# A change to a kernel

A Trainium2 kernel in raw Bass. Each change is traced through the code before it is run; then its result is given, and at the end why.

## The kernel

This version passes the check below.

~~~python
import math
from contextlib import ExitStack
import concourse.bass as bass
from concourse import mybir
ALU = mybir.AluOpType
ACT = mybir.ActivationFunctionType
AX = mybir.AxisListType
F32 = mybir.dt.float32
F32R = mybir.dt.float32r
EPS = 1e-5
def regions(T):
    third = T // 3
    rest = T - 2 * third
    return (0, 0, third), (2 * third, third, rest), (third, third + rest, third)
def moe_lowrank_kernel(nc, xT_d, w_d, cols_d, rows_d, base_d, W2_d, b2_d, out_d):
    D, B, T = xT_d.shape
    NE = w_d.shape[0]
    E = NE - 1
    SHARED = E
    NC = w_d.shape[2] // (2 * D)
    H = NC * 128
    R, QD = b2_d.shape
    Q = QD // D
    REGIONS = regions(T)
    HEAD, PROP = REGIONS[0][2], REGIONS[1][2]
    SPAN = {0: (0, T), 1: (0, HEAD + PROP), 2: (HEAD, T), 3: (0, T), SHARED: (0, T)}
    HALVES = 2
    HB = B // HALVES
    ORDER = (SHARED, 0, 3, 1, 2)
    CHUNKS = HALVES * NE * NC
    LAG = 3
    NZ, NH = 3, 5
    HALF_ROWS = HB * R
    STEP = 128 + HB
    def unit(i):
        u = i // NC
        return u // NE, ORDER[u % NE], i % NC, u
    with ExitStack() as ctx:
        def sb(name, shape, dt=F32):
            return ctx.enter_context(nc.sbuf_tensor(name, shape, dt))
        def pb(name):
            return ctx.enter_context(nc.psum_tensor(name, [128, 512], F32))
        def sem(name):
            return ctx.enter_context(nc.semaphore(name))
        xT = sb("xT", [128, B, T])
        w = sb("w", [128, NE, 2, H])
        cols = sb("cols", [128, cols_d.shape[1]])
        rows = sb("rows", [8, rows_d.shape[1]])
        base = sb("base", [128, 2, 128])
        W2 = sb("W2", [128, R, QD])
        b2 = sb("b2", [2 * HALF_ROWS, QD])
        EB1 = B
        EB2 = EB1 + NE * NC
        BIAS1 = EB2 + NE
        GAMMA, BETA = BIAS1 + 1, BIAS1 + 2
        GW = BETA + 1
        TW = GW + 3 * E
        OWN = TW + 2 * E
        condT = cols[:, 0:B]
        gw = cols[:, GW:TW].rearrange("p (k e) -> p k e", k=3)
        tw = cols[:, TW:OWN]
        own = cols[0:2 * HALF_ROWS, OWN:OWN + HB]
        W1 = cols[:, OWN + HB:OWN + HB + 128]
        cond = rows[:, 0:128]
        gate_b = rows[0:1, 128:128 + E]
        time_b = rows[0:1, 128 + E:128 + 3 * E]
        ident = rows[:, 128 + 3 * E:128 + 3 * E + 8]
        order_mask = rows[:, 136 + 3 * E:136 + 3 * E + 2 * E * E].rearrange("p (e t j) -> p e t j", e=E, t=2)
        down, upT = base[:, 0, :], base[:, 1, :]
        w_hi, w_lo = sb("w_hi", [128, NE, 2, H], F32R), sb("w_lo", [128, NE, 2, H], F32R)
        x_hi, x_lo = sb("x_hi", [128, B, T], F32R), sb("x_lo", [128, B, T], F32R)
        W2_hi, W2_lo = sb("W2_hi", [128, R, QD], F32R), sb("W2_lo", [128, R, QD], F32R)
        wide = sb("wide", [128, R * STEP], F32R)
        h = sb("h", [128, NH, 512])
        h_hi, h_lo = sb("h_hi", [128, NH, 512], F32R), sb("h_lo", [128, NH, 512], F32R)
        acc = sb("acc", [128, B, T])
        mid = sb("mid", [128, B, T])
        oT = sb("oT", [128, B, T])
        ones = sb("ones", [8, 128])
        table_probe = sb("table_probe", [1, 1])
        sums = sb("sums", [128, 3, B])
        joint = sb("joint", [128, 3, B])
        pooled = sb("pooled", [128, 3, B])
        sil = sb("sil", [128, 4, B])
        mod_s = sb("mod_s", [8, 2 * E])
        lg = sb("lg", [8, 7, E])
        sc = sb("sc", [8, 6])
        cmp = sb("cmp", [8, E, 2, E])
        cmpm = sb("cmpm", [8, E, 2, E])
        wdiag = sb("wdiag", [8, B, E])
        wbc = sb("wbc", [128, B, E])
        br = sb("br", [128, 5, B])
        powers = sb("powers", [128, 1 + B + E])
        stats = sb("stats", [8, 6])
        mv = sb("mv", [8, 4])
        cn = sb("cn", [8, 128])
        cT = sb("cT", [128, B])
        hc = sb("hc", [128, B])
        part = sb("part", [2 * HALF_ROWS, QD])
        lr = sb("lr", [2 * HALF_ROWS, Q, D])
        spread = sb("spread", [2 * HALF_ROWS, 2, HB, D])
        WM = sb("WM", [128, B, 128])
        WO = sb("WO", [128, B, 128])
        half_neg, inv_e, base_e = powers[0:8, 0:1], powers[:, 1:1 + B], powers[0:8, 1 + B:1 + B + E]
        Z = [pb(f"Z{i}") for i in range(NZ)]
        Y = [pb(f"Y{i}") for i in range(2)]
        S = [pb(f"S{i}") for i in range(3)]
        x_in = [sem(f"x_in{i}") for i in range(HALVES)]
        w_in = [sem(f"w_in{k}") for k in range(2 * NE)]
        cols_in = sem("cols_in")
        rows_in = sem("rows_in")
        base_in = sem("base_in")
        W2_in = [sem(f"W2_in{c}") for c in range(2)]
        b2_in = sem("b2_in")
        out_done = sem("out_done")
        consts_ok = sem("consts_ok")
        rstd_ok = sem("rstd_ok")
        w_lo_pool = sem("w_lo_pool")
        W2_lo_ok = sem("W2_lo_ok")
        spread_ok = sem("spread_ok")
        cnT_ok = sem("cnT_ok")
        hpre_ok = sem("hpre_ok")
        logit_ok = sem("logit_ok")
        wbc_ok = sem("wbc_ok")
        adapt_ok = sem("adapt_ok")
        merge_ok = sem("merge_ok")
        z_ok = sem("z_ok")
        y_ok = sem("y_ok")
        mid_ok = sem("mid_ok")
        o_ok = sem("o_ok")
        exp_sil = sem("exp_sil")
        probed = sem("probed")
        x0_hi = sem("x0_hi")
        hc_ok = sem("hc_ok")
        exp_ok = sem("exp_ok")
        h_ok = sem("h_ok")
        hi_ok = sem("hi_ok")
        midg_ok = sem("midg_ok")
        ln_step = sem("ln_step")
        cn_ok = sem("cn_ok")
        cT_ok = sem("cT_ok")
        x1_hi = sem("x1_hi")
        x1_lo = sem("x1_lo")
        x_lo_ok = sem("x_lo_ok")
        w_hi_ok = sem("w_hi_ok")
        w_hi_act = sem("w_hi_act")
        w_lo_ok = sem("w_lo_ok")
        W2_hi_ok = sem("W2_hi_ok")
        pool_step = sem("pool_step")
        sil_step = sem("sil_step")
        gate_step = sem("gate_step")
        nmax_ok = sem("nmax_ok")
        shifted_ok = sem("shifted_ok")
        logits_read = sem("logits_read")
        wdiag_ok = sem("wdiag_ok")
        wbc_copied = sem("wbc_copied")
        br_step = sem("br_step")
        xb_ok = sem("xb_ok")
        wide_ok = sem("wide_ok")
        part_ok = sem("part_ok")
        lr_ok = sem("lr_ok")
        merged = sem("merged")
        lo_ok = sem("lo_ok")
        acc_ok = sem("acc_ok")
        acc_early = sem("acc_early")
        o_copied = sem("o_copied")
        ACT_HI = 2
        DVE_LO = 1
        def w_part(tile, k):
            return tile[:, ORDER[k // 2], k % 2, :]
        def wait_hi(eng, k):
            if k < ACT_HI:
                eng.wait_ge(w_hi_act, k + 1)
            else:
                eng.wait_ge(w_hi_ok, k - ACT_HI + 1)
        def wait_split(eng, k):
            if k < DVE_LO:
                eng.wait_ge(w_lo_ok, k + 1)
            else:
                eng.wait_ge(w_lo_pool, k - DVE_LO + 1)
        def half(hf):
            return slice(hf * HB, (hf + 1) * HB)
        PIECES = ((0, HB), (HB, HB + HB // 2), (HB + HB // 2, B))
        MID_BANK = (S[0], S[1], Z[0])
        OUT_BANK = (S[2], Z[1], Z[2])
        block = ctx.enter_context(nc.Block())
        @block.sync
        def _(sp):
            def load_w(k):
                e, f = ORDER[k // 2], k % 2
                sp.dma_start(w[:, e, f, :], w_d[e, :, f * H:(f + 1) * H]).then_inc(w_in[k], 16)
            sp.dma_start(rows[:], rows_d).then_inc(rows_in, 16)
            sp.dma_start(xT[:, half(0), :], xT_d[:, half(0), :]).then_inc(x_in[0], 16)
            load_w(0)
            sp.dma_start(cols[:], cols_d).then_inc(cols_in, 16)
            load_w(1)
            sp.dma_start(xT[:, half(1), :], xT_d[:, half(1), :]).then_inc(x_in[1], 16)
            for k in range(2, 2 * NE):
                load_w(k)
            for c in range(2):
                rs = slice(c * R // 2, (c + 1) * R // 2)
                sp.dma_start(W2[:, rs, :], W2_d[:, rs, :]).then_inc(W2_in[c], 16)
            sp.dma_start(base[:], base_d).then_inc(base_in, 16)
            for hf in range(HALVES):
                sp.dma_start(b2[hf * HALF_ROWS:(hf + 1) * HALF_ROWS, :],
                             b2_d.unsqueeze(1).broadcast_to([R, HB, QD])).then_inc(b2_in, 16)
            for n, (b0, b1) in enumerate(PIECES):
                sp.wait_ge(o_copied, n + 1)
                sp.dma_start(out_d[:, b0:b1, :], oT[:, b0:b1, :]).then_inc(out_done, 16)
            sp.wait_ge(out_done, 16 * len(PIECES))
        @block.gpsimd
        def _(pool):
            pool.memset(wide[:].bitcast(F32), 0.0).then_inc(consts_ok, 1)
            pool.memset(half_neg, -0.5).then_inc(consts_ok, 1)
            pool.memset(inv_e, math.exp(-1)).then_inc(consts_ok, 1)
            pool.memset(base_e, math.e).then_inc(consts_ok, 1)
            pool.memset(ones[:], 1.0).then_inc(consts_ok, 1)
            pool.wait_ge(ln_step, 3)
            pool.wait_ge(consts_ok, 4)
            pool.tensor_tensor(mv[:, 3:4], mv[:, 2:3], half_neg, ALU.pow).then_inc(rstd_ok, 1)
            pool.wait_ge(cols_in, 16)
            pool.tensor_tensor(sil[:, 0, :], inv_e, condT, ALU.pow).then_inc(exp_sil, 1)
            def weight_lo(k):
                wait_hi(pool, k)
                pool.tensor_tensor(w_part(w_lo, k), w_part(w, k), w_part(w_hi, k).bitcast(F32),
                                   ALU.subtract).then_inc(w_lo_pool, 1)
            def add_bias(hf, src):
                xs = half(hf)
                for g, (_, p0, n) in enumerate(REGIONS):
                    pool.tensor_tensor(acc[:, xs, p0:p0 + n], src[:, xs, p0:p0 + n],
                                       br[:, g, xs].unsqueeze(2).broadcast_to([128, HB, n]),
                                       ALU.add).then_inc(xb_ok, 1)
            for k in range(DVE_LO, 4):
                weight_lo(k)
            pool.wait_ge(shifted_ok, 1)
            pool.tensor_tensor(lg[:, 2, :], base_e, lg[:, 0, :], ALU.pow).then_inc(exp_ok, 1)
            weight_lo(4)
            weight_lo(5)
            for k in range(6, 2 * NE):
                weight_lo(k)
            pool.wait_ge(x1_hi, 1)
            pool.tensor_tensor(x_lo[:, half(1), :], xT[:, half(1), :], x_hi[:, half(1), :].bitcast(F32),
                               ALU.subtract).then_inc(x1_lo, 1)
            for r in range(R):
                pool.wait_ge(W2_hi_ok, r + 1)
                pool.tensor_tensor(W2_lo[:, r, :], W2[:, r, :], W2_hi[:, r, :].bitcast(F32),
                                   ALU.subtract).then_inc(W2_lo_ok, 1)
            pool.wait_ge(br_step, 5)
            add_bias(1, xT)
            pool.wait_ge(lr_ok, 1)
            for k, q in ((0, 3), (1, 0)):
                pool.tensor_tensor(spread[:, k], lr[:, q, :].unsqueeze(1).broadcast_to([2 * HALF_ROWS, HB, D]),
                                   own.unsqueeze(2).broadcast_to([2 * HALF_ROWS, HB, D]),
                                   ALU.mult).then_inc(spread_ok, 1)
            pool.wait_ge(acc_ok, NE)
            add_bias(0, acc)
        @block.scalar
        def _(act):
            act.wait_ge(consts_ok, 5)
            nc.scalar.activation(table_probe[:], ones[0:1, 0:1], ACT.Gelu).then_inc(probed, 1)
            act.wait_ge(x_in[0], 16)
            nc.scalar.activation(x_hi[:, half(0), :], xT[:, half(0), :], ACT.Copy).then_inc(x0_hi, 1)
            act.wait_ge(w_in[0], 16)
            nc.scalar.activation(w_part(w_hi, 0), w_part(w, 0), ACT.Copy).then_inc(w_hi_act, 1)
            act.wait_ge(w_in[1], 16)
            nc.scalar.activation(w_part(w_hi, 1), w_part(w, 1), ACT.Copy).then_inc(w_hi_act, 1)
            act.wait_ge(cols_in, 16)
            act.wait_ge(hpre_ok, 1)
            nc.scalar.activation(hc[:], S[2][:, 0:B], ACT.Gelu, bias=cols[:, BIAS1:BIAS1 + 1]).then_inc(hc_ok, 1)
            def gelu(i):
                _, e, c, _ = unit(i)
                lo, hi = SPAN[e]
                n = HB * (hi - lo)
                act.wait_ge(z_ok, i + 1)
                if i >= NH:
                    act.wait_ge(lo_ok, i - NH + 1)
                b = EB1 + e * NC + c
                nc.scalar.activation(h[:, i % NH, 0:n], Z[i % NZ][:, 0:n], ACT.Gelu_apprx_tanh,
                                     bias=cols[:, b:b + 1]).then_inc(h_ok, 1)
            def hidden_hi(i):
                _, e, _, _ = unit(i)
                lo, hi = SPAN[e]
                n = HB * (hi - lo)
                act.wait_ge(h_ok, i + 1)
                if i >= NH:
                    act.wait_ge(y_ok, i - NH + 1)
                nc.scalar.activation(h_hi[:, i % NH, 0:n], h[:, i % NH, 0:n], ACT.Copy).then_inc(hi_ok, 1)
            for i in range(CHUNKS + 1):
                if i < CHUNKS:
                    gelu(i)
                if i >= 1:
                    hidden_hi(i - 1)
            for n, (b0, b1) in enumerate(PIECES):
                act.wait_ge(mid_ok, n + 1)
                nc.scalar.activation(mid[:, b0:b1, :].rearrange("p b t -> p (b t)"),
                                     MID_BANK[n][:, 0:(b1 - b0) * T], ACT.Gelu).then_inc(midg_ok, 1)
        @block.tensor
        def _(pe):
            def warm_up(products):
                pe.wait_ge(consts_ok, 1)
                for _ in range(products):
                    pe.matmul(Y[0][:], wide[:, 0:128], wide[:, 0:512], start=True, stop=True)
            def cond_turned():
                pe.wait_ge(rows_in, 16)
                pe.wait_ge(cn_ok, 1)
                pe.transpose(S[1][:, 0:B], cn[:], ident).then_inc(cnT_ok, 1)
            def cond_hidden():
                pe.wait_ge(cols_in, 16)
                pe.wait_ge(cT_ok, 1)
                pe.matmul(S[2][:, 0:B], W1, cT[:], start=True, stop=True).then_inc(hpre_ok, 1)
            def z_product(i):
                hf, e, c, _ = unit(i)
                lo, hi = SPAN[e]
                n = hi - lo
                if c == 0 and i > 0:
                    wait_split(pe, 2 * ORDER.index(e))
                    pe.wait_ge((x_lo_ok, x1_lo)[hf], 1)
                if i >= NZ:
                    pe.wait_ge(h_ok, i - NZ + 1)
                o = Z[i % NZ][:, 0:HB * n].rearrange("p (b t) -> p b t", b=HB)
                xs = half(hf)
                ws = slice(c * 128, (c + 1) * 128)
                if i == 0:
                    pe.wait_ge(x0_hi, 1)
                    wait_hi(pe, 0)
                pe.matmul(o, w_hi[:, e, 0, ws], x_hi[:, xs, lo:hi], start=True, stop=False)
                if i == 0:
                    pe.wait_ge(x_lo_ok, 1)
                pe.matmul(o, w_hi[:, e, 0, ws], x_lo[:, xs, lo:hi], start=False, stop=False)
                if i == 0:
                    wait_split(pe, 0)
                pe.matmul(o, w_lo[:, e, 0, ws], x_hi[:, xs, lo:hi], start=False, stop=True).then_inc(z_ok, 1)
            def y_product(i):
                _, e, c, u = unit(i)
                lo, hi = SPAN[e]
                n = HB * (hi - lo)
                if c == 0:
                    wait_split(pe, 2 * ORDER.index(e) + 1)
                    if u >= 2:
                        pe.wait_ge(acc_ok, u - 1)
                pe.wait_ge(lo_ok, i + 1)
                o = Y[u % 2][:, 0:n]
                s = i % NH
                ws = slice(c * 128, (c + 1) * 128)
                pe.matmul(o, w_hi[:, e, 1, ws], h_hi[:, s, 0:n], start=(c == 0), stop=False)
                pe.matmul(o, w_lo[:, e, 1, ws], h_hi[:, s, 0:n], start=False, stop=False)
                pe.matmul(o, w_hi[:, e, 1, ws], h_lo[:, s, 0:n], start=False, stop=(c == NC - 1)).then_inc(y_ok, 1)
            def logits():
                pe.wait_ge(consts_ok, 5)
                pe.wait_ge(sil_step, 3)
                pe.matmul(S[0][0:8, 8:8 + 2 * E], sil[:, 3, :], tw, start=True, stop=False)
                pe.matmul(S[0][0:8, 8:8 + 2 * E], ones[0:1, 0:8], time_b, start=False, stop=True)
                pe.wait_ge(pool_step, 7)
                for k in range(3):
                    pe.matmul(S[0][0:8, 0:E], pooled[:, k, :], gw[:, k, :], start=(k == 0), stop=False)
                pe.matmul(S[0][0:8, 0:E], ones[0:1, 0:8], gate_b, start=False, stop=True).then_inc(logit_ok, 1)
            def spread_weights():
                pe.wait_ge(wdiag_ok, 1)
                pe.matmul(S[1][:, 0:B * E], ones[:], wdiag[:].rearrange("p b e -> p (b e)"),
                          start=True, stop=True).then_inc(wbc_ok, 1)
            def adaptive(r0, r1):
                pe.wait_ge(wide_ok, 2)
                pe.wait_ge(logits_read, 1)
                for r in range(r0, r1):
                    pe.wait_ge(W2_lo_ok, r + 1)
                    ws = wide[:, r * 128:(r + 1) * 128]
                    pe.matmul(S[0][:], ws, W2_hi[:, r, :], start=(r == 0), stop=False)
                    mm = pe.matmul(S[0][:], ws, W2_lo[:, r, :], start=False, stop=(r == R - 1))
                if r1 == R:
                    mm.then_inc(adapt_ok, 1)
            def merge(m):
                hf, kind = m % 2, m // 2
                rr = slice(hf * HALF_ROWS, (hf + 1) * HALF_ROWS)
                pe.wait_ge(spread_ok, kind + 1)
                if m == 0:
                    pe.wait_ge(wbc_copied, 1)
                elif m == 1:
                    pe.wait_ge(hc_ok, 1)
                else:
                    pe.wait_ge(merged, m - 1)
                pe.matmul(S[1 + m % 2][:], lr[rr, 2 - kind, :], spread[rr, kind].rearrange("p b n -> p (b n)"),
                          start=True, stop=True).then_inc(merge_ok, 1)
            def mid_product(n):
                b0, b1 = PIECES[n]
                if n == 0:
                    pe.wait_ge(xb_ok, 6)
                    pe.wait_ge(lr_ok, 1)
                    pe.wait_ge(merged, 2)
                elif n == 1:
                    pe.wait_ge(acc_early, 1)
                    pe.wait_ge(merged, 3)
                else:
                    pe.wait_ge(acc_ok, HALVES * NE)
                for b in range(b0, b1):
                    j = b - b0
                    mm = pe.matmul(MID_BANK[n][:, j * T:(j + 1) * T], WM[:, b, :], acc[:, b, :], start=True, stop=True)
                mm.then_inc(mid_ok, 1)
            def out_product(n):
                b0, b1 = PIECES[n]
                pe.wait_ge(midg_ok, n + 1)
                pe.wait_ge(merged, 4)
                for b in range(b0, b1):
                    j = b - b0
                    mm = pe.matmul(OUT_BANK[n][:, j * T:(j + 1) * T], WO[:, b, :], mid[:, b, :], start=True, stop=True)
                mm.then_inc(o_ok, 1)
            side = {3: [logits], 9: [spread_weights],
                    28: [lambda: merge(0)], 29: [lambda: merge(1)], 32: [lambda: merge(2)], 33: [lambda: merge(3)],
                    35: [lambda: mid_product(0)]}
            for r in range(R):
                side[15 + r] = [lambda r=r: adaptive(r, r + 1)]
            warm_up(6)
            cond_turned()
            warm_up(2)
            cond_hidden()
            for i in range(CHUNKS + LAG):
                if i < CHUNKS:
                    z_product(i)
                for job in side.get(i, []):
                    job()
                if i >= LAG:
                    y_product(i - LAG)
            out_product(0)
            mid_product(1)
            mid_product(2)
            out_product(1)
            out_product(2)
        @block.vector
        def _(dve):
            def weight_hi(k):
                dve.wait_ge(w_in[k], 16)
                nc.vector.tensor_copy(w_part(w_hi, k), w_part(w, k)).then_inc(w_hi_ok, 1)
            def weight_lo(k):
                wait_hi(dve, k)
                nc.vector.tensor_tensor(w_part(w_lo, k), w_part(w, k), w_part(w_hi, k).bitcast(F32),
                                        ALU.subtract).then_inc(w_lo_ok, 1)
            def x_lo_part(hf):
                xs = half(hf)
                dve.wait_ge(x0_hi, 1)
                nc.vector.tensor_tensor(x_lo[:, xs, :], xT[:, xs, :], x_hi[:, xs, :].bitcast(F32),
                                        ALU.subtract).then_inc(x_lo_ok, 1)
            def x1_hi_part():
                dve.wait_ge(x_in[1], 16)
                nc.vector.tensor_copy(x_hi[:, half(1), :], xT[:, half(1), :]).then_inc(x1_hi, 1)
            def adaptive_hi(r):
                dve.wait_ge(W2_in[r // (R // 2)], 16)
                nc.vector.tensor_copy(W2_hi[:, r, :], W2[:, r, :]).then_inc(W2_hi_ok, 1)
            def layer_norm():
                dve.wait_ge(rows_in, 16)
                nc.vector.bn_stats(stats[:], cond).then_inc(ln_step, 1)
                dve.wait_ge(ln_step, 1)
                nc.vector.bn_aggr(mv[:, 0:2], stats[:]).then_inc(ln_step, 1)
                dve.wait_ge(ln_step, 2)
                nc.vector.tensor_scalar(mv[:, 2:3], mv[:, 1:2], EPS, None, ALU.add).then_inc(ln_step, 1)
            def normed():
                dve.wait_ge(rstd_ok, 1)
                nc.vector.tensor_scalar(cn[:], cond, mv[:, 0:1], mv[:, 3:4], ALU.subtract, ALU.mult).then_inc(cn_ok, 1)
            def affine_cond():
                dve.wait_ge(cols_in, 16)
                dve.wait_ge(cnT_ok, 1)
                nc.vector.tensor_scalar(cT[:], S[1][:, 0:B], cols[:, GAMMA:GAMMA + 1], cols[:, BETA:BETA + 1],
                                        ALU.mult, ALU.add).then_inc(cT_ok, 1)
            def silu():
                dve.wait_ge(exp_sil, 1)
                nc.vector.tensor_scalar(sil[:, 1, :], sil[:, 0, :], 1.0, None, ALU.add).then_inc(sil_step, 1)
                dve.wait_ge(sil_step, 1)
                nc.vector.reciprocal(sil[:, 2, :], sil[:, 1, :]).then_inc(sil_step, 1)
                dve.wait_ge(sil_step, 2)
                nc.vector.tensor_tensor(sil[:, 3, :], sil[:, 2, :], condT, ALU.mult).then_inc(sil_step, 1)
            def pool_tokens():
                dve.wait_ge(x_in[0], 16)
                dve.wait_ge(x_in[1], 16)
                for g, (_, p0, n) in enumerate(REGIONS):
                    nc.vector.tensor_reduce(sums[:, g, :], xT[:, :, p0:p0 + n], AX.X, ALU.add).then_inc(pool_step, 1)
                dve.wait_ge(pool_step, 3)
                nc.vector.tensor_tensor(joint[:, 1:3, :], sums[:, 0:3:2, :],
                                        sums[:, 1, :].unsqueeze(1).broadcast_to([128, 2, B]),
                                        ALU.add).then_inc(pool_step, 1)
                dve.wait_ge(pool_step, 4)
                nc.vector.tensor_tensor(joint[:, 0, :], joint[:, 1, :], sums[:, 2, :], ALU.add).then_inc(pool_step, 1)
                nc.vector.tensor_scalar(pooled[:, 1:3, :], joint[:, 1:3, :], 1.0 / (HEAD + PROP), None,
                                        ALU.mult).then_inc(pool_step, 1)
                dve.wait_ge(pool_step, 6)
                nc.vector.tensor_scalar(pooled[:, 0, :], joint[:, 0, :], 1.0 / T, None, ALU.mult).then_inc(pool_step, 1)
            def gate_logits():
                dve.wait_ge(logit_ok, 1)
                nc.vector.tensor_copy(mod_s[:], S[0][0:8, 8:8 + 2 * E]).then_inc(gate_step, 1)
                dve.wait_ge(gate_step, 1)
                nc.vector.scalar_tensor_tensor(out=lg[:, 0, :], in0=mod_s[:, 0:E], scalar=1.0, in1=S[0][0:8, 0:E],
                                               op0=ALU.add, op1=ALU.mult).then_inc(logits_read, 1)
                dve.wait_ge(logits_read, 1)
                nc.vector.tensor_tensor(lg[:, 1, :], lg[:, 0, :], mod_s[:, E:2 * E], ALU.add).then_inc(gate_step, 1)
                dve.wait_ge(gate_step, 2)
                nc.vector.tensor_reduce(sc[:, 0:1], lg[:, 1, :], AX.X, ALU.max, negate=True).then_inc(nmax_ok, 1)
                dve.wait_ge(nmax_ok, 1)
                nc.vector.tensor_scalar(lg[:, 0, :], lg[:, 1, :], sc[:, 0:1], None, ALU.add).then_inc(shifted_ok, 1)
            def gate_softmax():
                dve.wait_ge(exp_ok, 1)
                nc.vector.tensor_reduce(sc[:, 1:2], lg[:, 2, :], AX.X, ALU.add).then_inc(gate_step, 1)
                dve.wait_ge(gate_step, 3)
                nc.vector.reciprocal(sc[:, 2:3], sc[:, 1:2]).then_inc(gate_step, 1)
                dve.wait_ge(gate_step, 4)
                nc.vector.tensor_scalar(lg[:, 3, :], lg[:, 2, :], sc[:, 2:3], None, ALU.mult).then_inc(gate_step, 1)
            def gate_largest():
                dve.wait_ge(gate_step, 5)
                p_j = lg[:, 3, :].unsqueeze(1).broadcast_to([8, E, E])
                p_e = lg[:, 3, :].unsqueeze(2).broadcast_to([8, E, E])
                nc.vector.tensor_tensor(cmp[:, :, 0, :], p_j, p_e, ALU.is_ge).then_inc(gate_step, 1)
                nc.vector.tensor_tensor(cmp[:, :, 1, :], p_j, p_e, ALU.is_gt).then_inc(gate_step, 1)
                dve.wait_ge(gate_step, 7)
                nc.vector.tensor_tensor(cmpm[:], cmp[:], order_mask, ALU.mult).then_inc(gate_step, 1)
                dve.wait_ge(gate_step, 8)
                nc.vector.tensor_reduce(lg[:, 4, :], cmpm[:].rearrange("p e t j -> p e (t j)"), AX.X,
                                        ALU.add).then_inc(gate_step, 1)
                dve.wait_ge(gate_step, 9)
                nc.vector.scalar_tensor_tensor(out=lg[:, 5, :], in0=lg[:, 4, :], scalar=1.5, in1=lg[:, 3, :],
                                               op0=ALU.is_lt, op1=ALU.mult,
                                               accum_out=sc[:, 3:4]).then_inc(gate_step, 1)
            def gate_weights():
                dve.wait_ge(gate_step, 10)
                nc.vector.tensor_scalar(sc[:, 4:5], sc[:, 3:4], 1e-8, None, ALU.add).then_inc(gate_step, 1)
                dve.wait_ge(gate_step, 11)
                nc.vector.reciprocal(sc[:, 5:6], sc[:, 4:5]).then_inc(gate_step, 1)
                dve.wait_ge(gate_step, 12)
                nc.vector.tensor_scalar(lg[:, 6, :], lg[:, 5, :], sc[:, 5:6], None, ALU.mult).then_inc(gate_step, 1)
                dve.wait_ge(gate_step, 13)
                nc.vector.tensor_tensor(wdiag[:], lg[:, 6, :].unsqueeze(1).broadcast_to([8, B, E]),
                                        ident.unsqueeze(2).broadcast_to([8, B, E]), ALU.mult).then_inc(wdiag_ok, 1)
            def copy_weights():
                dve.wait_ge(wbc_ok, 1)
                nc.vector.tensor_copy(wbc[:].rearrange("p b e -> p (b e)"), S[1][:, 0:B * E]).then_inc(wbc_copied, 1)
            def region_bias():
                def weight(e):
                    return wbc[:, :, e]
                def bias(e):
                    return cols[:, EB2 + e:EB2 + e + 1]
                dve.wait_ge(wbc_copied, 1)
                nc.vector.tensor_scalar(br[:, 3, :], weight(0), bias(0), bias(SHARED), ALU.mult,
                                        ALU.add).then_inc(br_step, 1)
                dve.wait_ge(br_step, 1)
                nc.vector.scalar_tensor_tensor(out=br[:, 4, :], in0=weight(3), scalar=bias(3), in1=br[:, 3, :],
                                               op0=ALU.mult, op1=ALU.add).then_inc(br_step, 1)
                dve.wait_ge(br_step, 2)
                nc.vector.scalar_tensor_tensor(out=br[:, 0, :], in0=weight(1), scalar=bias(1), in1=br[:, 4, :],
                                               op0=ALU.mult, op1=ALU.add).then_inc(br_step, 1)
                nc.vector.scalar_tensor_tensor(out=br[:, 2, :], in0=weight(2), scalar=bias(2), in1=br[:, 4, :],
                                               op0=ALU.mult, op1=ALU.add).then_inc(br_step, 1)
                dve.wait_ge(br_step, 4)
                nc.vector.scalar_tensor_tensor(out=br[:, 1, :], in0=weight(2), scalar=bias(2), in1=br[:, 0, :],
                                               op0=ALU.mult, op1=ALU.add).then_inc(br_step, 1)
            def hidden_lo(i):
                _, e, _, _ = unit(i)
                lo, hi = SPAN[e]
                n = HB * (hi - lo)
                s = i % NH
                dve.wait_ge(hi_ok, i + 1)
                if i >= NH:
                    dve.wait_ge(y_ok, i - NH + 1)
                nc.vector.tensor_tensor(h_lo[:, s, 0:n], h[:, s, 0:n], h_hi[:, s, 0:n].bitcast(F32),
                                        ALU.subtract).then_inc(lo_ok, 1)
            def accumulate(u, batches=range(HB)):
                hf, e = u // NE, ORDER[u % NE]
                lo, hi = SPAN[e]
                n = hi - lo
                dve.wait_ge(y_ok, NC * (u + 1))
                y = Y[u % 2]
                if e == SHARED:
                    src = xT
                    if hf == 1:
                        dve.wait_ge(xb_ok, 3)
                        src = acc
                    nc.vector.tensor_tensor(acc[:, half(hf), :].rearrange("p b t -> p (b t)"), y[:],
                                            src[:, half(hf), :].rearrange("p b t -> p (b t)"),
                                            ALU.add).then_inc(acc_ok, 1)
                    return
                dve.wait_ge(acc_ok, u)
                dve.wait_ge(wbc_copied, 1)
                for j in batches:
                    b = hf * HB + j
                    ins = nc.vector.scalar_tensor_tensor(
                        out=acc[:, b, lo:hi], in0=y[:, j * n:(j + 1) * n], scalar=wbc[:, b, e:e + 1],
                        in1=acc[:, b, lo:hi], op0=ALU.mult, op1=ALU.add)
                    if u == HALVES * NE - 1 and b == PIECES[1][1] - 1:
                        ins.then_inc(acc_early, 1)
                if j == HB - 1:
                    ins.then_inc(acc_ok, 1)
            def widen():
                dve.wait_ge(hc_ok, 1)
                dve.wait_ge(consts_ok, 1)
                v = wide[:].rearrange("p (r k) -> p r k", k=STEP)
                def place(part):
                    return v[:, :, 64 * part:64 * part + 64].rearrange("p r (h s) -> p r h s", h=HALVES)[:, :, :, 0:HB]
                src = hc[:].rearrange("p (h j) -> p h j", h=HALVES).unsqueeze(1).broadcast_to([128, R, HALVES, HB])
                nc.vector.tensor_copy(place(0), src).then_inc(wide_ok, 1)
                dve.wait_ge(wide_ok, 1)
                nc.vector.tensor_tensor(place(1), src, place(0).bitcast(F32), ALU.subtract).then_inc(wide_ok, 1)
            def adaptive_part():
                dve.wait_ge(adapt_ok, 1)
                dve.wait_ge(b2_in, 32)
                nc.vector.tensor_tensor(part[:], S[0][64:128, :], b2[:], ALU.add).then_inc(part_ok, 1)
            def adaptive_biased():
                dve.wait_ge(part_ok, 1)
                nc.vector.tensor_tensor(lr[:].rearrange("p q d -> p (q d)"), S[0][0:64, :], part[:],
                                        ALU.add).then_inc(lr_ok, 1)
            def merge_out(m):
                hf, kind = m % 2, m // 2
                dst, fixed = ((WM, down), (WO, upT))[kind]
                dve.wait_ge(base_in, 16)
                dve.wait_ge(merge_ok, m + 1)
                nc.vector.tensor_tensor(dst[:, half(hf), :], S[1 + m % 2][:].rearrange("p (b n) -> p b n", b=HB),
                                        fixed.unsqueeze(1).broadcast_to([128, HB, 128]), ALU.add).then_inc(merged, 1)
            def result(n):
                b0, b1 = PIECES[n]
                dve.wait_ge(o_ok, n + 1)
                nc.vector.scalar_tensor_tensor(
                    out=oT[:, b0:b1, :].rearrange("p b t -> p (b t)"),
                    in0=acc[:, b0:b1, :].rearrange("p b t -> p (b t)"), scalar=2.0,
                    in1=OUT_BANK[n][:, 0:(b1 - b0) * T], op0=ALU.mult, op1=ALU.add).then_inc(o_copied, 1)
            layer_norm()
            normed()
            x_lo_part(0)
            affine_cond()
            weight_lo(0)
            silu()
            weight_hi(2)
            pool_tokens()
            weight_hi(3)
            side = {0: [lambda: weight_hi(4)], 1: [gate_logits], 2: [lambda: weight_hi(5)],
                    3: [gate_softmax, lambda: weight_hi(6)], 4: [gate_largest], 5: [gate_weights],
                    6: [lambda: weight_hi(7)], 7: [lambda: weight_hi(8), lambda: weight_hi(9)],
                    8: [x1_hi_part], 9: [widen], 10: [copy_weights],
                    20: [region_bias], 23: [adaptive_part], 24: [adaptive_biased],
                    28: [lambda: merge_out(0)], 29: [lambda: merge_out(1)],
                    32: [lambda: merge_out(2)], 33: [lambda: merge_out(3)]}
            for r, i in enumerate((9, 11, 12, 13, 14, 16, 16, 17)):
                side.setdefault(i, []).append(lambda r=r: adaptive_hi(r))
            for u in range(HALVES * NE - 1):
                i = NC * (u + 1) - 1 + LAG
                if u % NE == 0:
                    side.setdefault(i, []).append(lambda u=u: accumulate(u))
                elif u == HALVES * NE - 2:
                    side.setdefault(i + 1, []).append(lambda u=u: accumulate(u))
                else:
                    side.setdefault(i, []).append(lambda u=u: accumulate(u, range(HB // 2)))
                    side.setdefault(i + 1, []).insert(0, lambda u=u: accumulate(u, range(HB // 2, HB)))
            for i in range(CHUNKS):
                hidden_lo(i)
                for job in side.get(i, []):
                    job()
            accumulate(HALVES * NE - 1)
            for n in range(len(PIECES)):
                result(n)
def kernel(x, cond_1024, L0_cond_gate_w, L0_cond_gate_b, L0_cond_time_w, L0_cond_time_b, L0_cond_ew1, L0_cond_eb1,
           L0_cond_ew2, L0_cond_eb2, L0_cond_sw1, L0_cond_sb1, L0_cond_sw2, L0_cond_sb2, L1_cond_base_up,
           L1_cond_base_down, L1_cond_ln_gamma, L1_cond_ln_beta, L1_cond_W1, L1_cond_bias1, L1_cond_W2,
           L1_cond_bias2):
    import numpy as np
    import concourse.bacc as bacc
    from concourse import mybir as _mybir
    from concourse.bass_utils import run_bass_kernel_spmd
    x = np.asarray(x)
    B, T, D = x.shape
    E, _, H = L0_cond_ew1.shape
    Q = 4
    R = L1_cond_W2.shape[1] // (Q * D)
    f = x.dtype
    spans = [slice(t0, t0 + n) for t0, _, n in regions(T)]
    xT = np.transpose(x, (2, 0, 1))
    xT = np.concatenate([xT[:, :, s] for s in spans], axis=2)
    first = np.concatenate([L0_cond_ew1, np.asarray(L0_cond_sw1)[None]])
    second = np.concatenate([L0_cond_ew2, np.asarray(L0_cond_sw2)[None]])
    second = second.reshape(E + 1, H // 128, 128, D).transpose(0, 2, 1, 3).reshape(E + 1, 128, H * D // 128)
    w = np.concatenate([first, second], axis=2)
    eb1 = np.concatenate([L0_cond_eb1, np.asarray(L0_cond_sb1)[None]]).reshape(-1, 128).T
    eb2 = np.concatenate([L0_cond_eb2, np.asarray(L0_cond_sb2)[None]]).T
    three = np.stack([L1_cond_bias1, L1_cond_ln_gamma, L1_cond_ln_beta], axis=1)
    gw = np.asarray(L0_cond_gate_w).reshape(3, D, E).transpose(1, 0, 2).reshape(D, 3 * E)
    hb = B // 2
    own = np.zeros((128, hb), f)
    for p in range(2 * hb * R):
        own[p, p % hb] = 1
    cols = np.concatenate([np.asarray(cond_1024).T, eb1, eb2, three, gw, L0_cond_time_w, own, L1_cond_W1], axis=1)
    order = np.zeros((8, E, 2, E), f)
    for e in range(E):
        order[:, e, 0, :e] = 1
        order[:, e, 1, e + 1:] = 1
    biases = np.zeros((8, 3 * E), f)
    biases[0, :E] = L0_cond_gate_b
    biases[0, E:] = L0_cond_time_b
    rows = np.concatenate([cond_1024, biases, np.eye(8, dtype=f), order.reshape(8, -1)], axis=1)
    base = np.stack([L1_cond_base_down, np.asarray(L1_cond_base_up).T], axis=1)
    W2 = np.asarray(L1_cond_W2).reshape(128, Q * D, R).transpose(0, 2, 1)
    b2 = np.asarray(L1_cond_bias2).reshape(Q * D, R).T
    nc = bacc.Bacc("TRN2", target_bir_lowering=False, num_devices=1)
    arrays, args = {}, []
    for name, a in (("xT", xT), ("w", w), ("cols", cols), ("rows", rows), ("base", base), ("W2", W2), ("b2", b2)):
        arrays[f"in_{name}"] = np.ascontiguousarray(a)
        args.append(nc.dram_tensor(f"in_{name}", a.shape, _mybir.dt.from_np(a.dtype), kind="ExternalInput").ap())
    out = nc.dram_tensor("out_0", xT.shape, _mybir.dt.from_np(f), kind="ExternalOutput").ap()
    moe_lowrank_kernel(nc, *args, out)
    r = run_bass_kernel_spmd(nc, [arrays], core_ids=[0])
    oT = r.results[0]["out_0"]
    back = np.concatenate([oT[:, :, p0:p0 + n] for _, p0, n in sorted(regions(T))], axis=2)
    return np.ascontiguousarray(np.transpose(back, (1, 2, 0)))
~~~

## The check

Each version is built for the chip and then run in the instruction-level simulator with its race detector on. The run must end, and the outputs must be finite and agree with the reference within bounds. A version can fail by a data race, a semaphore race, a deadlock, NaN or inf, wrong values, a read of memory that it has not written, or a refusal by the build. The simulator fills memory that was never written with NaN and refuses most reads of bytes that still belong to an earlier tile. The race detector takes semaphore waits and drains, with what follows from them, as order. Queue order serves between TensorE's matmuls and transposes, except in the row-tile case below; on another engine it does not order a compute instruction's write after an earlier compute instruction's read, whatever the distance. It also counts as data races, when nothing orders them, two engines on one PSUM bank and 32-partition quadrant, reads included; two matmuls from different row tiles of one tiling mode into one bank and quadrant; and two Pool instructions in which different Q7 cores both read or both write the same 16 partitions, the cores being counted from each operand's start partition. A wait on an engine's compute instruction covers its earlier compute instructions. Most reads of SBUF or PSUM bytes last written under another tensor's name are refused, padding included.

## Change 1, to the kernel above

~~~diff
--- before.py
+++ after.py
@@ -164,15 +164,15 @@
         acc_ok = sem("acc_ok")
         acc_early = sem("acc_early")
         o_copied = sem("o_copied")
-        ACT_HI = 2
+        ACT_HI = (0, 1, 5, 7, 9)
         DVE_LO = 1
         def w_part(tile, k):
             return tile[:, ORDER[k // 2], k % 2, :]
         def wait_hi(eng, k):
-            if k < ACT_HI:
-                eng.wait_ge(w_hi_act, k + 1)
+            if k in ACT_HI:
+                eng.wait_ge(w_hi_act, ACT_HI.index(k) + 1)
             else:
-                eng.wait_ge(w_hi_ok, k - ACT_HI + 1)
+                eng.wait_ge(w_hi_ok, k - sum(j < k for j in ACT_HI) + 1)
         def wait_split(eng, k):
             if k < DVE_LO:
                 eng.wait_ge(w_lo_ok, k + 1)
@@ -256,14 +256,15 @@
             add_bias(0, acc)
         @block.scalar
         def _(act):
+            def weight_hi(k):
+                act.wait_ge(w_in[k], 16)
+                nc.scalar.activation(w_part(w_hi, k), w_part(w, k), ACT.Copy).then_inc(w_hi_act, 1)
             act.wait_ge(consts_ok, 5)
             nc.scalar.activation(table_probe[:], ones[0:1, 0:1], ACT.Gelu).then_inc(probed, 1)
             act.wait_ge(x_in[0], 16)
             nc.scalar.activation(x_hi[:, half(0), :], xT[:, half(0), :], ACT.Copy).then_inc(x0_hi, 1)
-            act.wait_ge(w_in[0], 16)
-            nc.scalar.activation(w_part(w_hi, 0), w_part(w, 0), ACT.Copy).then_inc(w_hi_act, 1)
-            act.wait_ge(w_in[1], 16)
-            nc.scalar.activation(w_part(w_hi, 1), w_part(w, 1), ACT.Copy).then_inc(w_hi_act, 1)
+            weight_hi(0)
+            weight_hi(1)
             act.wait_ge(cols_in, 16)
             act.wait_ge(hpre_ok, 1)
             nc.scalar.activation(hc[:], S[2][:, 0:B], ACT.Gelu, bias=cols[:, BIAS1:BIAS1 + 1]).then_inc(hc_ok, 1)
@@ -285,11 +286,16 @@
                 if i >= NH:
                     act.wait_ge(y_ok, i - NH + 1)
                 nc.scalar.activation(h_hi[:, i % NH, 0:n], h[:, i % NH, 0:n], ACT.Copy).then_inc(hi_ok, 1)
-            for i in range(CHUNKS + 1):
-                if i < CHUNKS:
-                    gelu(i)
-                if i >= 1:
-                    hidden_hi(i - 1)
+            weight_at = {3: 5, 6: 7, 8: 9}
+            gelu(0)
+            hidden_hi(0)
+            gelu(1)
+            for i in range(2, CHUNKS):
+                gelu(i)
+                hidden_hi(i - 1)
+                if i in weight_at:
+                    weight_hi(weight_at[i])
+            hidden_hi(CHUNKS - 1)
             for n, (b0, b1) in enumerate(PIECES):
                 act.wait_ge(mid_ok, n + 1)
                 nc.scalar.activation(mid[:, b0:b1, :].rearrange("p b t -> p (b t)"),
@@ -403,7 +409,7 @@
                     j = b - b0
                     mm = pe.matmul(OUT_BANK[n][:, j * T:(j + 1) * T], WO[:, b, :], mid[:, b, :], start=True, stop=True)
                 mm.then_inc(o_ok, 1)
-            side = {3: [logits], 9: [spread_weights],
+            side = {4: [logits], 9: [spread_weights],
                     28: [lambda: merge(0)], 29: [lambda: merge(1)], 32: [lambda: merge(2)], 33: [lambda: merge(3)],
                     35: [lambda: mid_product(0)]}
             for r in range(R):
@@ -466,62 +472,74 @@
                 nc.vector.reciprocal(sil[:, 2, :], sil[:, 1, :]).then_inc(sil_step, 1)
                 dve.wait_ge(sil_step, 2)
                 nc.vector.tensor_tensor(sil[:, 3, :], sil[:, 2, :], condT, ALU.mult).then_inc(sil_step, 1)
-            def pool_tokens():
+            def sum_tokens():
                 dve.wait_ge(x_in[0], 16)
                 dve.wait_ge(x_in[1], 16)
                 for g, (_, p0, n) in enumerate(REGIONS):
                     nc.vector.tensor_reduce(sums[:, g, :], xT[:, :, p0:p0 + n], AX.X, ALU.add).then_inc(pool_step, 1)
+            def pool_tokens():
                 dve.wait_ge(pool_step, 3)
                 nc.vector.tensor_tensor(joint[:, 1:3, :], sums[:, 0:3:2, :],
                                         sums[:, 1, :].unsqueeze(1).broadcast_to([128, 2, B]),
                                         ALU.add).then_inc(pool_step, 1)
+            def pool_all():
                 dve.wait_ge(pool_step, 4)
                 nc.vector.tensor_tensor(joint[:, 0, :], joint[:, 1, :], sums[:, 2, :], ALU.add).then_inc(pool_step, 1)
                 nc.vector.tensor_scalar(pooled[:, 1:3, :], joint[:, 1:3, :], 1.0 / (HEAD + PROP), None,
                                         ALU.mult).then_inc(pool_step, 1)
+            def pool_mean():
                 dve.wait_ge(pool_step, 6)
                 nc.vector.tensor_scalar(pooled[:, 0, :], joint[:, 0, :], 1.0 / T, None, ALU.mult).then_inc(pool_step, 1)
-            def gate_logits():
+            def gate_scaled():
                 dve.wait_ge(logit_ok, 1)
                 nc.vector.tensor_copy(mod_s[:], S[0][0:8, 8:8 + 2 * E]).then_inc(gate_step, 1)
                 dve.wait_ge(gate_step, 1)
                 nc.vector.scalar_tensor_tensor(out=lg[:, 0, :], in0=mod_s[:, 0:E], scalar=1.0, in1=S[0][0:8, 0:E],
                                                op0=ALU.add, op1=ALU.mult).then_inc(logits_read, 1)
+            def gate_shifted():
                 dve.wait_ge(logits_read, 1)
                 nc.vector.tensor_tensor(lg[:, 1, :], lg[:, 0, :], mod_s[:, E:2 * E], ALU.add).then_inc(gate_step, 1)
+            def gate_max():
                 dve.wait_ge(gate_step, 2)
                 nc.vector.tensor_reduce(sc[:, 0:1], lg[:, 1, :], AX.X, ALU.max, negate=True).then_inc(nmax_ok, 1)
                 dve.wait_ge(nmax_ok, 1)
                 nc.vector.tensor_scalar(lg[:, 0, :], lg[:, 1, :], sc[:, 0:1], None, ALU.add).then_inc(shifted_ok, 1)
-            def gate_softmax():
+            def gate_exp_sum():
                 dve.wait_ge(exp_ok, 1)
                 nc.vector.tensor_reduce(sc[:, 1:2], lg[:, 2, :], AX.X, ALU.add).then_inc(gate_step, 1)
+            def gate_softmax():
                 dve.wait_ge(gate_step, 3)
                 nc.vector.reciprocal(sc[:, 2:3], sc[:, 1:2]).then_inc(gate_step, 1)
                 dve.wait_ge(gate_step, 4)
                 nc.vector.tensor_scalar(lg[:, 3, :], lg[:, 2, :], sc[:, 2:3], None, ALU.mult).then_inc(gate_step, 1)
-            def gate_largest():
+            def gate_compare():
                 dve.wait_ge(gate_step, 5)
                 p_j = lg[:, 3, :].unsqueeze(1).broadcast_to([8, E, E])
                 p_e = lg[:, 3, :].unsqueeze(2).broadcast_to([8, E, E])
                 nc.vector.tensor_tensor(cmp[:, :, 0, :], p_j, p_e, ALU.is_ge).then_inc(gate_step, 1)
                 nc.vector.tensor_tensor(cmp[:, :, 1, :], p_j, p_e, ALU.is_gt).then_inc(gate_step, 1)
+            def gate_order():
                 dve.wait_ge(gate_step, 7)
                 nc.vector.tensor_tensor(cmpm[:], cmp[:], order_mask, ALU.mult).then_inc(gate_step, 1)
+            def gate_rank():
                 dve.wait_ge(gate_step, 8)
                 nc.vector.tensor_reduce(lg[:, 4, :], cmpm[:].rearrange("p e t j -> p e (t j)"), AX.X,
                                         ALU.add).then_inc(gate_step, 1)
+            def gate_largest():
                 dve.wait_ge(gate_step, 9)
                 nc.vector.scalar_tensor_tensor(out=lg[:, 5, :], in0=lg[:, 4, :], scalar=1.5, in1=lg[:, 3, :],
                                                op0=ALU.is_lt, op1=ALU.mult,
                                                accum_out=sc[:, 3:4]).then_inc(gate_step, 1)
-            def gate_weights():
+            def gate_norm():
                 dve.wait_ge(gate_step, 10)
                 nc.vector.tensor_scalar(sc[:, 4:5], sc[:, 3:4], 1e-8, None, ALU.add).then_inc(gate_step, 1)
+            def gate_inverse():
                 dve.wait_ge(gate_step, 11)
                 nc.vector.reciprocal(sc[:, 5:6], sc[:, 4:5]).then_inc(gate_step, 1)
+            def gate_weights():
                 dve.wait_ge(gate_step, 12)
                 nc.vector.tensor_scalar(lg[:, 6, :], lg[:, 5, :], sc[:, 5:6], None, ALU.mult).then_inc(gate_step, 1)
+            def gate_blocks():
                 dve.wait_ge(gate_step, 13)
                 nc.vector.tensor_tensor(wdiag[:], lg[:, 6, :].unsqueeze(1).broadcast_to([8, B, E]),
                                         ident.unsqueeze(2).broadcast_to([8, B, E]), ALU.mult).then_inc(wdiag_ok, 1)
@@ -620,14 +638,14 @@
             x_lo_part(0)
             affine_cond()
             weight_lo(0)
-            silu()
+            sum_tokens()
             weight_hi(2)
             pool_tokens()
-            weight_hi(3)
-            side = {0: [lambda: weight_hi(4)], 1: [gate_logits], 2: [lambda: weight_hi(5)],
-                    3: [gate_softmax, lambda: weight_hi(6)], 4: [gate_largest], 5: [gate_weights],
-                    6: [lambda: weight_hi(7)], 7: [lambda: weight_hi(8), lambda: weight_hi(9)],
-                    8: [x1_hi_part], 9: [widen], 10: [copy_weights],
+            silu()
+            side = {0: [lambda: weight_hi(3), pool_all], 1: [pool_mean, lambda: weight_hi(4)],
+                    2: [gate_scaled, lambda: weight_hi(6), gate_shifted], 3: [gate_max, lambda: weight_hi(8)],
+                    4: [gate_exp_sum], 5: [gate_softmax], 6: [gate_compare], 7: [gate_order, x1_hi_part, gate_rank],
+                    8: [gate_largest, widen, gate_norm], 9: [gate_inverse], 10: [gate_weights], 11: [copy_weights],
                     20: [region_bias], 23: [adaptive_part], 24: [adaptive_biased],
                     28: [lambda: merge_out(0)], 29: [lambda: merge_out(1)],
                     32: [lambda: merge_out(2)], 33: [lambda: merge_out(3)]}
~~~

### Trace

1. The diff, in order.
 - `ACT_HI` becomes `(0, 1, 5, 7, 9)`, and `wait_hi` recomputes its thresholds on `w_hi_act` and `w_hi_ok`.
 - The scalar block gets `weight_hi(k)`, used for k = 0 and 1 as before.
 - The scalar loop is rewritten: gelu(0), hidden_hi(0), gelu(1), then gelu(i), hidden_hi(i-1), with weights 5, 7, 9 after i = 3, 6, 8.
 - The tensor block moves `logits` from side 3 to side 4. `spread_weights` stays at 9.
 - The vector helpers are cut into smaller ones: `sum_tokens`, `pool_tokens`, `pool_all`, `pool_mean`, `gate_scaled` up to `gate_weights` and `gate_blocks`.
 - The vector prologue is reordered and its `side` table refilled for trips 0 to 11.

2. Sizes. `Y[u % 2]` is read whole (512) for HB*T columns. The side tables and slices (`S[0][64:128, :]` against 2*HALF_ROWS rows) fit B = 8, HB = 4, R = 8, T = 128. With side entries up to 35 and ten units, NC = 4 and CHUNKS = 40. REGIONS have widths 42, 44, 42.

3. Does `wait_hi` still name the right increment? ACT emits 0, 1, 5, 7, 9, giving `w_hi_act` values 1 to 5, and `index(k) + 1` returns those. The vector engine emits 2 (prologue), 3 (trip 0), 4 (trip 1), 6 (trip 2), 8 (trip 3). The formula gives k=2: 2-2+1 = 1, k=3: 2, k=4: 3, k=6: 6-3+1 = 4, k=8: 8-4+1 = 5. The mapping is exact, and every weight part is written once. `w_part(w_hi, k)` is read by Pool only after that count, and by the tensor engine after the lo split, which follows from it.

4. Does the new scalar order stall the first trips? gelu(2) needs `z_ok` 3, and z(0) to z(2) have no `h_ok` wait. hidden_hi(1) follows gelu(2). z(3) needs `h_ok` 1 and z(4) needs `h_ok` 2 plus `w_lo_pool` 2, that is weight_lo(2), fed by weight_hi(2) in the vector prologue. The three inserted ACT copies wait only on `w_in`. These trips run.

5. Does `logits` at tensor trip 4 get its operands? It waits `sil_step` 3 (prologue) and `pool_step` 7. The increments are 3 in `sum_tokens`, 1 in `pool_tokens`, 2 in `pool_all` (vector trip 0), 1 in `pool_mean` (trip 1). Vector trip 1 begins with hidden_lo(1), needing `hi_ok` 2, which needs gelu(2) and z(2), all before tensor trip 4. `pool_all` waits 4 for `joint[:, 1:3]`, and `pool_mean` waits 6, covering `joint[:, 0]`. `pooled` is complete at 7. No stall or race there.

6. Gate chain start. `gate_scaled` at vector trip 2 follows hidden_lo(2), which needs gelu(3) and z(3), then `logit_ok`. The tensor engine reaches logits after z(4). `gate_shifted` leaves `gate_step` 2; `gate_max` at trip 3 waits for it before rewriting `lg[:, 0, :]`, so the earlier read is ordered. `shifted_ok` frees Pool, whose exp gives `exp_ok` for `gate_exp_sum` at trip 4. Pool then makes weight_lo(4), so z(8) finds `w_lo_pool` 4. Trip 8 of the tensor engine is reachable.

7. Middle trips. The vector engine's hidden_lo(i) waits `hi_ok` i+1. ACT issues hidden_hi(i) only after gelu(i+1), which waits `z_ok` i+2, that is z(i+1). So vector trip i cannot pass its first line until the tensor engine has done z(i+1). For i = 5: z(6) comes after y(2) in tensor trip 5, needing `lo_ok` 3, so it holds. For i = 8: z(9) is needed. It is issued at the top of tensor trip 9, before that trip's side job, so it holds, and vector trip 8 runs `gate_largest, widen, gate_norm`, leaving `gate_step` 11.

8. Tensor trip 9. After z(9) the side job is `spread_weights`, with `pe.wait_ge(wdiag_ok, 1)`. Who increments `wdiag_ok`? Only the instruction in `gate_blocks`. The new vector table holds 8: `[gate_largest, widen, gate_norm]`, 9: `[gate_inverse]`, 10: `[gate_weights]`, 11: `[copy_weights]`. The name `gate_blocks` appears in no entry, nor in the prologue or in the loops that append `adaptive_hi` and `accumulate`. In the old code that instruction was the tail of `gate_weights`, called at side 5. After the split nothing issues it, so `wdiag_ok` stays 0.

9. Would placement at trip 10 alone have stood? hidden_lo(9) needs `hi_ok` 10, so gelu(10), `z_ok` 11, so z(10), which the tensor engine issues after trip 9's wait. Vector trips 9 and 10 are therefore behind the very wait that needs the gate weights. `gate_inverse` at trip 9 is itself unreachable. The cycle is: tensor on `wdiag_ok`, vector on `hi_ok` 10, ACT on `z_ok` 11. The stop is independent of timing.

10. The remaining hunks, up to that stop. `x1_hi_part` at trip 7 writes the second half of `x_hi`, unread before `x1_lo`. `widen` at trip 8 writes `wide` after `hc_ok`; the warm-up reads of `wide` precede cond_hidden's matmul in the same queue, which `hpre_ok` and then `hc_ok` follow. The Trainium skill states that MATMULs complete in program order, so those reads are covered. `S[0]` is read by `gate_scaled` only after `logit_ok`, and the first `adaptive` lies at trip 15, never reached. `S[2]` and `S[1]` keep their old waits. The moved reads use the same tiles, and no new operand form or memory space is introduced for an engine: an SBUF to SBUF Copy on ACT was already in use for parts 0 and 1.

11. Weighing. No race or unwritten read appears before tensor trip 9, and nothing there invites a build refusal. The certain fault is the wait on `wdiag_ok`, whose only increment is never issued and whose producers would be stranded behind it anyway. The run is expected to stop in a deadlock, with tensor, scalar and vector engines all waiting and Pool held at its later waits.

Verdict before the run: it deadlocks (chance of passing: 2 in 100).

### Result

The version deadlocked.

~~~text
DeadlockException: Deadlock detected!
simulate(): machine quiescent with 45 timeline(s) still parked — deadlock:
  core 0 I-113: parked on SemWait { wait: SyncWait { sync_type: semaphore, id: 151, ant_name: Some("W2_hi_ok"), wait_mode: sem_ge_imm, wait_value: Some(1), wait_reg: None }, receive_overhead_ns: 35 }
  core 0 I-206: parked on SemWait { wait: SyncWait { sync_type: semaphore, id: 130, ant_name: Some("z_ok"), wait_mode: sem_ge_imm, wait_value: Some(11), wait_reg: None }, receive_overhead_ns: 4 }
  core 0 I-493: parked on SemWait { wait: SyncWait { sync_type: semaphore, id: 158, ant_name: Some("wdiag_ok"), wait_mode: sem_ge_imm, wait_value: Some(1), wait_reg: None }, receive_overhead_ns: 29 }
[cut]
~~~

## Trying a fix

Steps 8 and 9 found it: I-493 waits on `wdiag_ok` 1, I-206 on `z_ok` 11, while `gate_blocks` is never called. The repair issues it at vector trip 9, moves `spread_weights` to tensor trip 10, and returns `copy_weights` to trip 10, ahead of `accumulate(1)`, which waits on `wbc_copied`.

~~~diff
--- before.py
+++ after.py
@@ -410,5 +410,5 @@
                     mm = pe.matmul(OUT_BANK[n][:, j * T:(j + 1) * T], WO[:, b, :], mid[:, b, :], start=True, stop=True)
                 mm.then_inc(o_ok, 1)
-            side = {4: [logits], 9: [spread_weights],
+            side = {4: [logits], 10: [spread_weights],
                     28: [lambda: merge(0)], 29: [lambda: merge(1)], 32: [lambda: merge(2)], 33: [lambda: merge(3)],
                     35: [lambda: mid_product(0)]}
@@ -646,5 +646,6 @@
                     2: [gate_scaled, lambda: weight_hi(6), gate_shifted], 3: [gate_max, lambda: weight_hi(8)],
                     4: [gate_exp_sum], 5: [gate_softmax], 6: [gate_compare], 7: [gate_order, x1_hi_part, gate_rank],
-                    8: [gate_largest, widen, gate_norm], 9: [gate_inverse], 10: [gate_weights], 11: [copy_weights],
+                    8: [gate_largest, widen, gate_norm], 9: [gate_inverse, gate_weights, gate_blocks],
+                    10: [copy_weights],
                     20: [region_bias], 23: [adaptive_part], 24: [adaptive_biased],
                     28: [lambda: merge_out(0)], 29: [lambda: merge_out(1)],
~~~

Vector trip 9 needs `z(10)`, which now precedes the wait on `wdiag_ok`. Vector trip 10 needs `z(11)`, issued after the spread, and its `copy_weights` precedes the appended `accumulate(1)`. The gate counts 12 and 13 keep their order, and `S[1]` keeps its waits. The remaining risk is a race or a later stall that the early stop hid; the later tables are as in the passing version, so that risk is small. Chance of passing: 93 in 100.

The patched version passed the check.

The patch adds the missing call to `gate_blocks` and moves three jobs: `gate_weights` from vector trip 10 to 9, `spread_weights` from tensor trip 9 to 10, and `copy_weights` from vector trip 11 to 10. The run confirms that these edits together let the program end with right values and no race in the simulator; it was not run on a chip. It does not test any of them alone. The patch cures the fault and adds no wait. It gives up part of the change's spreading: `gate_inverse`, `gate_weights` and `gate_blocks` now share vector trip 9.

## Why change 1 failed

The rule comes from the code: an engine stays at a wait until its count arrives. Before the change the increment was the tail of `gate_weights` at vector trip 5, which needs only z(6), well ahead of tensor trip 9. The debugging page of the Trainium skill names an unsatisfiable set of semaphore waits as a usual cause of kernel hangs, so a chip would hang too (not run).

The trace in hindsight. The forecast was right. Step 8 decided it, and step 9 gave the exact `z_ok` 11 that the message prints. Three details are wrong, and none changes the forecast. Step 3 says that the tensor engine reads `w_hi` after the lo split, but in z(0) the first two matmuls read part 0 after `wait_hi(pe, 0)` alone, before `wait_split(pe, 0)`; the direct wait orders those reads. Step 7 says for every i that ACT issues `hidden_hi(i)` only after `gelu(i+1)`, but `hidden_hi(0)` now comes before `gelu(1)`, and the last `hidden_hi` has no later gelu; for the trips that step 7 uses, the order holds. Step 10 calls the second half of `x_hi` unread before `x1_lo`, but Pool's subtract reads it to make `x1_lo`, after waiting for `x1_hi`. NC = 4 in step 2 is inferred from the side entries, since no shape is printed.

The trace missed a second deadlock: `accumulate(1, ...)` is appended at 4*2-1+3 = 10 and waits `wbc_copied`, while `copy_weights` moved to 11 on the same engine. The base kernel had it at 10, ahead of the appended call, and the patched version puts it back there. No run showed this fault by itself.

To carry over. When a helper is split and its parts are rescheduled over trips, check that each part has a call. Then check that each increment can be reached without first passing a wait that needs it, on its own engine as well as across the engines whose progress gates its trip. Trip numbers of two engines cannot be compared directly: here vector trip 9 needs the `z_product(10)` of tensor trip 10.
